# A change to a kernel

A Trainium2 kernel in raw Bass. Each change is traced through the code before it is run; then its result is given, and at the end why.

## The inputs

The reference program's inputs, by name, type and shape:

~~~text
x: float32 [16, 128, 128]
ctx_1024: float32 [16, 128, 128]
L0_attn_Wq: float32 [128, 128]
L0_attn_bq: float32 [128]
L0_attn_Wk: float32 [128, 128]
L0_attn_bk: float32 [128]
L0_attn_Wv: float32 [128, 128]
L0_attn_bv: float32 [128]
L0_attn_Wo: float32 [128, 128]
L0_attn_bo: float32 [128]
L0_xattn_Wq: float32 [128, 128]
L0_xattn_Wk: float32 [128, 128]
L0_xattn_Wv: float32 [128, 128]
L0_xattn_bv: float32 [128]
L0_xattn_Wo: float32 [128, 128]
L0_xattn_bo: float32 [128]
L0_ffn_router_w1: float32 [128, 128]
L0_ffn_router_w2: float32 [128, 16]
L0_ffn_w1: float32 [16, 128, 256]
L0_ffn_w2: float32 [16, 128, 256]
L0_ffn_w3: float32 [16, 256, 128]
~~~

## The kernel

This version passes the check below.

~~~python
import numpy as np
import concourse.bass as bass
from concourse import mybir
from contextlib import ExitStack
B, S, D = 16, 128, 128
H, HD = 16, 8
E, CAP, F = 16, 32, 256
HT = 4
NG = B // HT
MT = F // 128
EPS = 1e-5
SCALE = HD ** -0.5
MASKED = -1e30
RSQRT_MAGIC = 1597463007
NEWTON = 3
LOW_BITS = 12
C_ID, C_IOTA = 0, 128
C_END = C_IOTA + CAP
WQ, WK, WV, WO, XQ, XK, XV, XO, RW1 = range(9)
BV, BO, XBV, XBO = range(4)
def constants():
    c = np.zeros((128, C_END), np.float32)
    c[:, C_ID:C_ID + 128] = np.eye(128)
    p = np.arange(128)
    c[:, C_IOTA:C_IOTA + CAP] = np.arange(1, CAP + 1)
    own = np.zeros((128, HT), np.float32)
    own[p, (p // HD) % HT] = 1.0
    q, k = p[:, None], p[None, :]
    causal = np.where(k <= q, 0.0, MASKED)
    strict = np.where((k < q) | ((q == 0) & (k == 0)), 0.0, MASKED)
    return np.concatenate([c, own], 1), np.stack([np.eye(128), causal, strict], 1).astype(np.float32)
def decoder_kernel(nc, x, ctx_t, consts, masks, weights, bias_cols, bias_rows, rw2, expert_w, scratch, out):
    f32, f32r, bf16, i32 = mybir.dt.float32, mybir.dt.float32r, mybir.dt.bfloat16, mybir.dt.int32
    ALU, ACT, AX = mybir.AluOpType, mybir.ActivationFunctionType, mybir.AxisListType
    ctx = ExitStack()
    with ctx:
        def sb(name, shape, dt=f32):
            return ctx.enter_context(nc.sbuf_tensor(name, shape, dt))
        def ps(name, shape):
            return ctx.enter_context(nc.psum_tensor(name, shape, f32))
        def sem(name):
            return ctx.enter_context(nc.semaphore(name))
        resid = sb("resid", [128, B, 128])
        kv = sb("kv", [128, 4 * B * 128])
        q_parts = kv[:, 0:1024].rearrange("p (s t) -> p s t", s=2)
        k_parts = kv[:, 1024:2048].rearrange("p (s t) -> p s t", s=2)
        ctx_all = kv[:, 2048:4096].rearrange("p (g t) -> p g t", g=NG)
        vt = kv[:, 4096:6144].rearrange("p (b k) -> p b k", b=B)
        late = sb("late", [128, B * 4 * 128])
        q_stack = [sb(f"q_stack{b}", [128, 4, 128]) for b in range(HT)]
        k_stack = late[:, 0:4096].rearrange("p (r g b t) -> p r g b t", r=2, g=4, b=HT)
        work = sb("work", [128, 8192])
        cst = sb("cst", [128, C_END + HT])
        maskf = sb("maskf", [128, 3, 128])
        ident = cst[:, C_ID:C_ID + 128]
        iota = cst[:, C_IOTA:C_IOTA + CAP]
        own = cst[:, C_END:C_END + HT]
        ident_b = sb("ident_b", [128, 128], bf16)
        mask_b = [sb(f"mask_b{i}", [128, HT, 128], bf16) for i in range(2)]
        wt = sb("wt", [128, 9, 128])
        wo_own = [sb(f"wo_own{i}", [128, HT, 128]) for i in range(2)]
        bcol = sb("bcol", [128, 2])
        bq_scaled = sb("bq_scaled", [128, 1])
        brow = sb("brow", [128, 4, 128])
        table_in = sb("table_in", [128, 1])
        table_out = sb("table_out", [128, 6])
        rw2p = sb("rw2p", [128, 32])
        keys_bd = [sb(f"keys_bd{r}", [128, 4, HT, 128], f32r) for r in range(2)]
        values = [sb(f"values{r}", [128, 128]) for r in range(2)]
        probs = [work[:, 4096 + 1024 * u:5120 + 1024 * u].rearrange("p (h k) -> p h k", h=8) for u in (0, 1)]
        probs_t = [work[:, 6144 + 512 * i:6656 + 512 * i] for i in range(4)]
        neg_max = [sb(f"neg_max{u}", [128, 8]) for u in range(2)]
        sums = [sb(f"sums{r}", [128, H]) for r in range(2)]
        rec_small = sb("rec_small", [128, H])
        rec = [sb(f"rec{r}", [128, H, HD]) for r in range(2)]
        rec_t = [sb(f"rec_t{r}", [128, 128]) for r in range(2)]
        heads = [sb(f"heads{r}", [128, HT, 128]) for r in range(2)]
        bn6 = sb("bn6", [128, B, 6])
        mv = sb("mv", [128, B, 2])
        var = sb("var", [128, B])
        rs = sb("rs", [128, B])
        tmp = sb("tmp", [128, B])
        rsi = sb("rsi", [128, B], i32)
        normed4 = sb("normed4", [128, HT, 128])
        normed4_t = sb("normed4_t", [128, HT, 128])
        ctx4 = sb("ctx4", [128, HT, 128])
        lneg = sb("lneg", [128, NG])
        zsum = sb("zsum", [128, NG])
        top = sb("top", [128, NG, CAP])
        tsum = sb("tsum", [128, NG])
        ones = sb("ones", [128, NG, 128])
        def by_group(area, i):
            return area[:, 512 * i:512 * i + 512].rearrange("p (g t) -> p g t", g=NG)
        norm_t = [by_group(kv, g) for g in range(NG)]
        hid = [by_group(kv, NG + g) for g in range(NG)]
        probs_e, left, picked = [by_group(kv, 2 * NG + i) for i in range(3)]
        norm = work[:, 0:2048].rearrange("p (b d) -> p b d", b=B)
        place = [by_group(work, 4 + i) for i in range(2)]
        place_t = [by_group(work, 6 + i) for i in range(2)]
        sel = [sb(f"sel{r}", [128, E, CAP]) for r in range(3)]
        selw = [sb(f"selw{r}", [128, E, CAP]) for r in range(2)]
        scatter = late[:, :].rearrange("p (b m t) -> p b m t", b=B, m=4)
        exp_in = kv[:, :].rearrange("p (e b c) -> p e b c", e=E, b=B)
        exp_out = work[:, :].rearrange("p (b m d) -> p b m d", b=B, m=4)
        exp_out_g = work[:, :].rearrange("p (g b m d) -> p g b m d", g=NG, b=HT, m=4)
        ws = [sb(f"ws{r}", [128, 3 * F]) for r in range(4)]
        w1s = [w[:, 0:F] for w in ws]
        w2s = [w[:, F:2 * F] for w in ws]
        w3s = [w[:, 2 * F:3 * F].rearrange("p (m d) -> p m d", m=MT) for w in ws]
        gate_s = [sb(f"gate_s{m}", [128, 512]) for m in range(MT)]
        act_s = [sb(f"act_s{r}", [128, MT, 512]) for r in range(2)]
        y_s = [sb(f"y_s{r}", [128, NG, 128]) for r in range(2)]
        score_p = ps("score_p", [128, 4, HT, 128])
        turn_p = [ps(f"turn_p{i}", [128, HT, 128]) for i in range(2)]
        heads_p = ps("heads_p", [128, HT, 128])
        aux_p = ps("aux_p", [128, HT, 128])
        banks = [score_p[:, i] for i in range(4)] + [turn_p[0][:], turn_p[1][:], heads_p[:], aux_p[:]]
        s_x = [sem(f"s_x{g}") for g in range(NG)]
        s_const = sem("s_const")
        s_ctx = sem("s_ctx")
        s_ctx4 = sem("s_ctx4")
        s_dve_const = sem("s_dve_const")
        s_pool_const = sem("s_pool_const")
        s_stats = sem("s_stats")
        s_rs = sem("s_rs")
        s_n4 = sem("s_n4")
        s_n4t = sem("s_n4t")
        s_n4c = sem("s_n4c")
        s_qp = sem("s_qp")
        s_kp = sem("s_kp")
        s_vp = sem("s_vp")
        s_qk_out = sem("s_qk_out")
        s_split = sem("s_split")
        s_q_written = sem("s_q_written")
        s_k_written = sem("s_k_written")
        s_q_stack = [sem(f"s_q_stack{b}") for b in range(HT)]
        s_k_stack = sem("s_k_stack")
        s_v_out = sem("s_v_out")
        s_biased = sem("s_biased")
        s_keys = sem("s_keys")
        s_v = sem("s_v")
        s_scored = sem("s_scored")
        s_maxed = sem("s_maxed")
        s_exped = sem("s_exped")
        s_rec = sem("s_rec")
        s_rec_turned = sem("s_rec_turned")
        s_rec_copied = sem("s_rec_copied")
        s_turned = sem("s_turned")
        s_turn_copied = sem("s_turn_copied")
        s_turn3_copied = sem("s_turn3_copied")
        s_mixed = sem("s_mixed")
        s_heads = sem("s_heads")
        s_projected = sem("s_projected")
        s_added = sem("s_added")
        s_norm = sem("s_norm")
        s_norm3 = sem("s_norm3")
        s_norm_t = sem("s_norm_t")
        s_norm_tc = sem("s_norm_tc")
        s_hid = sem("s_hid")
        s_hid_s = sem("s_hid_s")
        s_logits = sem("s_logits")
        s_lmax = sem("s_lmax")
        s_lexp = sem("s_lexp")
        s_place = sem("s_place")
        s_place_t = sem("s_place_t")
        s_place_c = sem("s_place_c")
        s_sel = sem("s_sel")
        s_selw = sem("s_selw")
        s_gathered = sem("s_gathered")
        s_gat_copied = sem("s_gat_copied")
        s_scat = sem("s_scat")
        s_scat_copied = sem("s_scat_copied")
        s_w = [sem(f"s_w{r}") for r in range(4)]
        s_gate = sem("s_gate")
        s_value = sem("s_value")
        s_silu = sem("s_silu")
        s_act = sem("s_act")
        s_y = sem("s_y")
        s_yc = sem("s_yc")
        s_yd = [sem(f"s_yd{r}") for r in range(2)]
        s_comb = sem("s_comb")
        s_fin = sem("s_fin")
        s_out = sem("s_out")
        COMBINE_BANKS = (6, 7, 0, 1, 2, 3, 4, 5)
        turn_bank = (None, banks[1], banks[2], banks[4])
        hidden_bank = (banks[3], banks[1], banks[2], banks[5])
        logit_bank = (banks[0], banks[0], banks[0], banks[6])
        STACKED = 16 * 4
        CONSTS = 16 * 6
        block = ctx.enter_context(nc.Block())
        JOBS = 2 * B
        PREPS = JOBS // HT
        def at_least(n, least):
            return not isinstance(n, int) or n >= least
        def steps(engine, step, slot):
            step(0)
            with engine.Fori(1, 3) as k:
                step(k, SELF)
            step(3)
            step(4)
            with engine.Fori(5, 7) as k:
                step(k, CROSS)
            step(7)
            slot(JOBS, 0, PREPS)
            slot(JOBS + 1, 1, PREPS)
        SELF, CROSS = 0, 1
        KEYS, QUERIES, VALUES, TURN = range(4)
        def kind_of(n, kind):
            return kind if not isinstance(n, int) else SELF if n < B else CROSS
        def has_next(k):
            return not isinstance(k, int) or k < PREPS - 1
        def next_kind(k, kind):
            return kind if not isinstance(k, int) else SELF if k + 1 < NG else CROSS
        def batches_of(q, kind):
            return (q if kind == SELF else q - NG) * HT
        def batches_ahead(k, kind):
            return (k + 2) % NG * HT if isinstance(k, int) else ((2 if kind == SELF else 6) - k) * (B - HT)
        def parity(k, kind):
            return k % 2 if isinstance(k, int) else k * -1 + (2 if kind == SELF else 6)
        def next_parity(k, kind):
            return (k + 1) % 2 if isinstance(k, int) else k - (1 if kind == SELF else 5)
        def newton(vector, engine, cols):
            v, y, w = var[:, cols], rs[:, cols], tmp[:, cols]
            for i in range(NEWTON):
                if i > 0:
                    engine.drain()
                vector.tensor_tensor(w, y, y, ALU.mult)
                engine.drain()
                vector.tensor_tensor(w, w, v, ALU.mult)
                engine.drain()
                vector.tensor_scalar(w, w, -0.5, 1.5, ALU.mult, ALU.add)
                engine.drain()
                last = vector.tensor_tensor(y, y, w, ALU.mult)
            return last
        @block.sync
        def _(sp):
            for g in range(NG):
                sp.dma_start(resid[:, HT * g:HT * g + HT, :],
                             x[HT * g:HT * g + HT].rearrange("b s d -> s b d")).then_inc(s_x[g], 16)
                if g == 0:
                    sp.dma_start(cst[:], consts).then_inc(s_const, 16)
                    sp.dma_start(wt[:], weights).then_inc(s_const, 16)
                    sp.dma_start(maskf[:], masks).then_inc(s_const, 16)
                    sp.dma_start(bcol[:], bias_cols).then_inc(s_const, 16)
                    sp.dma_start(brow[:], bias_rows).then_inc(s_const, 16)
            sp.wait_ge(s_pool_const, 1)
            sp.dma_start(rw2p[:, 0:E], rw2).then_inc(s_const, 16)
            sp.dma_start(ctx_all, ctx_t).then_inc(s_ctx, 16)
            def write_parts(q, i):
                sp.wait_ge(s_split, q * 2 + i + 1)
                sp.dma_start(scratch[i], (k_parts, q_parts)[i]).then_inc((s_k_written, s_q_written)[i], 16)
            def stack_keys(q, r):
                if at_least(q, 2):
                    sp.wait_ge(s_keys, q * 4 - 4)
                sp.wait_ge(s_k_written, q * 16 + 16)
                for s in range(4):
                    sp.dma_start(k_stack[32 * s:32 * s + 32, r].rearrange("p g b t -> p g (b t)"),
                                 scratch[KEYS, :, (0, 1, 0, 1)[s], :].rearrange("(g p) t -> p g t", g=4)).then_inc(s_k_stack, 16)
            def stack_queries(q):
                sp.wait_ge(s_q_written, q * 16 + 16)
                for b in range(HT):
                    if at_least(q, 1):
                        sp.wait_ge(s_scored, (q * 4 + b) * 2 - 6)
                    for s in range(4):
                        sp.dma_start(q_stack[b][32 * s:32 * s + 32],
                                     scratch[QUERIES, :, (0, 0, 1, 1)[s], 128 * b:128 * b + 128]
                                     .rearrange("(g p) t -> p g t", g=4)).then_inc(s_q_stack[b], 16)
            def stack(q, r):
                write_parts(q, KEYS)
                stack_keys(q, r)
                write_parts(q, QUERIES)
                stack_queries(q)
            write_parts(0, KEYS)
            write_parts(0, QUERIES)
            stack_keys(0, 0)
            stack_queries(0)
            stack(1, 1)
            with sp.Fori(1, PREPS // 2) as q2:
                for r in range(2):
                    stack(q2 * 2 + r, r)
            def load(e, e4):
                sp.dma_start(ws[e4][:], expert_w[e]).then_inc(s_w[e4], 16)
            def spread(m, e4):
                sp.wait_ge(s_yc, m * 4 + e4 + 1)
                for b4 in range(HT):
                    dst = exp_out_g[CAP * e4:CAP * e4 + CAP, :, b4, m, :]
                    sp.dma_start(dst, y_s[e4 % 2][CAP * b4:CAP * b4 + CAP, :, :]).then_inc(s_yd[e4 % 2], 16)
            for e4 in range(4):
                load(e4, e4)
            with sp.Fori(0, E // 4 - 1) as m:
                for e4 in range(4):
                    sp.wait_ge(s_y, m * 4 + e4 + 1)
                    load(m * 4 + e4 + 4, e4)
                    spread(m, e4)
            for e4 in range(4):
                spread(E // 4 - 1, e4)
            for g in range(NG):
                sp.wait_ge(s_fin, NG + g + 1)
                sp.dma_start(out[HT * g:HT * g + HT].rearrange("b s d -> s b d"),
                             resid[:, HT * g:HT * g + HT, :]).then_inc(s_out, 16)
            sp.wait_ge(s_out, 16 * NG)
        @block.tensor
        def _(pe):
            pe.wait_ge(s_const, CONSTS)
            def piece(q, i, kind, bank):
                wq, wk, wv = (WQ, WK, WV) if kind == SELF else (XQ, XK, XV)
                source = normed4_t if kind == SELF else ctx4
                if i == TURN:
                    pe.wait_ge(s_n4, q + 1)
                    for b in range(HT):
                        last = nc.tensor.transpose(bank[:, b, :], normed4[:, b, :], ident)
                    last.then_inc(s_n4t, 1)
                elif i == QUERIES:
                    pe.wait_ge(s_n4c, q + 1)
                    nc.tensor.matmul(bank, wt[:, wq, :], normed4_t[:], start=True, stop=True).then_inc(s_qp, 1)
                elif i == KEYS:
                    if kind == CROSS:
                        pe.wait_ge(s_ctx4, q - NG + 1)
                    else:
                        pe.wait_ge(s_n4c, q + 1)
                    nc.tensor.matmul(bank, wt[:, wk, :], source[:], start=True, stop=True).then_inc(s_kp, 1)
                else:
                    for b in range(HT):
                        last = nc.tensor.matmul(bank[:, b, :], source[:, b, :], wt[:, wv, :], start=True, stop=True)
                    last.then_inc(s_vp, 1)
            for i, which in enumerate((TURN, KEYS, QUERIES, VALUES)):
                piece(0, which, SELF, banks[i])
            piece(1, TURN, SELF, aux_p[:])
            pe.wait_ge(s_dve_const, 1)
            def score(n, b, u, kind):
                if at_least(n, 1):
                    pe.wait_ge(s_exped, n * 2 + u - 1)
                elif u == 0:
                    pe.wait_ge(s_qk_out, 2)
                    pe.wait_ge(s_v_out, 1)
                if u == 0:
                    pe.wait_ge(s_keys, n + 1)
                    pe.wait_ge(s_q_stack[b], (n - b) * 16 + 64)
                for i in (2 * u, 2 * u + 1):
                    nc.tensor.matmul(score_p[:, i], ident_b[:], mask_b[kind][:], start=True, stop=False)
                    last = nc.tensor.matmul(score_p[:, i], q_stack[b][:, i, :].bitcast(f32r), keys_bd[b % 2][:, i, :, :],
                                            start=False, stop=True)
                last.then_inc(s_scored, 1)
            def turn(n, g):
                if g % 2 == 0:
                    pe.wait_ge(s_exped, n * 2 + g // 2 + 1)
                if g >= 2:
                    pe.wait_ge(s_turn_copied, n * 3 + g - 1)
                elif at_least(n, 1):
                    pe.wait_ge((s_turn_copied, s_turn3_copied)[g], (n * 3, n)[g])
                for j in range(HT):
                    last = nc.tensor.transpose(turn_p[g % 2][:, j, :], probs[g // 2][:, HT * (g % 2) + j, :], ident)
                last.then_inc(s_turned, 1)
            def mix(n, r, g):
                if g == 0:
                    pe.wait_ge(s_v, n + 1)
                    if at_least(n, 1):
                        pe.wait_ge(s_added, n)
                if g < 3:
                    pe.wait_ge(s_turn_copied, n * 3 + g + 1)
                else:
                    pe.wait_ge(s_turn3_copied, n + 1)
                rows = slice(32 * g, 32 * g + 32)
                last = nc.tensor.matmul(heads_p[rows], values[r][:, rows], probs_t[g], start=True, stop=True)
                if g == 3:
                    last.then_inc(s_mixed, 1)
            def turn_rec(n, r, b, k):
                pe.wait_ge(s_rec, n + 1)
                if b == 0 and not (isinstance(k, int) and k == PREPS):
                    pe.wait_ge(s_n4c, k + 2)
                elif not has_next(k):
                    pe.wait_ge(s_rec_copied, n)
                elif b == VALUES + 1:
                    pe.wait_ge(s_v_out, k + 2)
                else:
                    pe.wait_ge(s_qk_out, k * 2 + 2 + b)
                nc.tensor.transpose(aux_p[:, 0, :], rec[r][:].rearrange("p h i -> p (h i)"), ident).then_inc(s_rec_turned, 1)
            def project(n, r, kind):
                pe.wait_ge(s_heads, n + 1)
                for j in range(HT):
                    last = nc.tensor.matmul(heads_p[:, 0, :], heads[r][:, j, :], wo_own[kind][:, j, :],
                                            start=(j == 0), stop=(j == HT - 1))
                last.then_inc(s_projected, 1)
            def slot(n, b, k, kind=None):
                r = b % 2
                has, has1, has2 = not isinstance(n, int) or n < JOBS, at_least(n, 1) and (not isinstance(n, int) or n <= JOBS), at_least(n, 2)
                if has:
                    score(n, b, 0, kind_of(n, kind))
                if has2:
                    project(n - 2, r, kind_of(n - 2 if isinstance(n, int) else n, kind))
                if has1:
                    turn(n - 1, 0)
                    turn(n - 1, 1)
                    turn_rec(n - 1, 1 - r, b, k)
                if has:
                    score(n, b, 1, kind_of(n, kind))
                if has1:
                    mix(n - 1, 1 - r, 0)
                    mix(n - 1, 1 - r, 1)
                    turn(n - 1, 2)
                    turn(n - 1, 3)
                if has_next(k) and has:
                    if has1:
                        pe.wait_ge(s_rec_copied, n)
                    piece(k + 2 if b == TURN else k + 1, b, next_kind(k, kind), aux_p[:])
                if has1:
                    mix(n - 1, 1 - r, 2)
                    mix(n - 1, 1 - r, 3)
            def step(k, kind=None):
                for b in range(HT):
                    slot(k * HT + b, b, k, kind)
            steps(pe, step, slot)
            def turn_tokens(g):
                pe.wait_ge(*((s_norm, g) if g < NG - 1 else (s_norm3, 1)))
                for b in range(HT):
                    last = nc.tensor.transpose(turn_bank[g][:, b, :], norm[:, HT * g + b, :], ident)
                last.then_inc(s_norm_t, 1)
            def hidden(g):
                if g > 0:
                    pe.wait_ge(s_norm_tc, g)
                nc.tensor.matmul(hidden_bank[g], wt[:, RW1, :], (norm_t[g] if g else normed4_t[:]), start=True, stop=True).then_inc(s_hid, 1)
            def logits(g):
                pe.wait_ge(s_hid_s, g + 1)
                for b in range(HT):
                    last = nc.tensor.matmul(logit_bank[g][32 * b:32 * b + 32, g, :], rw2p[:], hid[g][:, b, :],
                                            start=True, stop=True)
                last.then_inc(s_logits, 1)
            pe.wait_ge(s_exped, JOBS * 2)
            hidden(0)
            for g in range(1, NG - 1):
                turn_tokens(g)
            for g in range(1, NG - 1):
                hidden(g)
            for g in range(NG - 1):
                logits(g)
            turn_tokens(NG - 1)
            hidden(NG - 1)
            logits(NG - 1)
            for i in range(2):
                pe.wait_ge(s_place, i + 1)
                for g in range(NG):
                    last = nc.tensor.transpose(banks[1 + i][:, g, :], place[i][:, g, :], ident)
                last.then_inc(s_place_t, 1)
            def gather(b):
                pe.wait_ge(s_sel, b + 1)
                if b >= 2:
                    pe.wait_ge(s_gat_copied, b - 1)
                nc.tensor.matmul(banks[4 + b % 2], norm[:, b, :], sel[b % 3][:], start=True, stop=True).then_inc(s_gathered, 1)
            pe.wait_ge(s_norm, 3)
            gather(0)
            for b in range(B):
                if b < B - 1:
                    gather(b + 1)
                pe.wait_ge(s_selw, b + 1)
                if b >= 2:
                    pe.wait_ge(s_scat_copied, b - 1)
                for m in range(4):
                    last = nc.tensor.transpose(banks[6 + b % 2][:, m, :], selw[b % 2][:, 4 * m:4 * m + 4, :], ident)
                last.then_inc(s_scat, 1)
            def gate_value(e, e4):
                pe.wait_ge(s_w[e4], (e - e4) * 4 + 16)
                for m in range(MT):
                    if not (isinstance(e, int) and e == 0):
                        pe.wait_ge(s_act, e * MT + m - 1)
                    cols = slice(128 * m, 128 * m + 128)
                    nc.tensor.matmul(banks[m], w1s[e4][:, cols], exp_in[:, e], start=True, stop=True).then_inc(s_gate, 1)
                    nc.tensor.matmul(banks[2 + m], w2s[e4][:, cols], exp_in[:, e], start=True, stop=True).then_inc(s_value, 1)
            def outputs(e, e4):
                r = e4 % 2
                pe.wait_ge(s_act, e * MT + MT)
                if not (isinstance(e, int) and e < 2):
                    pe.wait_ge(s_yc, e - 1)
                for g in range(NG):
                    for m in range(MT):
                        last = nc.tensor.matmul(banks[4 + r][:, g, :], act_s[r][:, m, 128 * g:128 * g + 128],
                                                w3s[e4][:, m, :], start=(m == 0), stop=(m == MT - 1))
                last.then_inc(s_y, 1)
            pe.wait_ge(s_gat_copied, B)
            gate_value(0, 0)
            for e4 in range(3):
                gate_value(e4 + 1, e4 + 1)
                outputs(e4, e4)
            with pe.Fori(1, E // 4) as m4:
                for e4 in range(4):
                    gate_value(m4 * 4 + e4, e4)
                    outputs(m4 * 4 + e4 - 1, (e4 + 3) % 4)
            outputs(E - 1, 3)
            def combine(g, bank, ms):
                for b in range(HT):
                    for m in ms:
                        last = nc.tensor.matmul(banks[bank][:, b, :], scatter[:, HT * g + b, m, :], exp_out[:, HT * g + b, m, :],
                                                start=(m == ms[0]), stop=(m == ms[-1]))
                last.then_inc(s_comb, 1)
            pe.wait_ge(s_act, E * MT)
            for r in range(2):
                pe.wait_ge(s_yd[r], 16 * HT * 6)
            pe.wait_ge(s_scat_copied, B)
            for g in range(NG):
                combine(g, COMBINE_BANKS[g], (0, 1, 2))
            for r in range(2):
                pe.wait_ge(s_yd[r], 16 * HT * 8)
            for g in range(NG):
                combine(g, COMBINE_BANKS[NG + g], (3,))
        @block.scalar
        def _(act):
            def load_table(i, function):
                nc.scalar.activation(table_out[:, i:i + 1], table_in[:], function)
            act.wait_ge(s_pool_const, 1)
            load_table(0, ACT.Exp)
            act.wait_ge(s_const, CONSTS)
            def piece(q, i, kind, bank):
                if i == TURN:
                    act.wait_ge(s_n4t, q + 1)
                    if at_least(q, 1):
                        act.wait_ge(s_qp, q)
                        act.wait_ge(s_vp, q)
                    nc.scalar.copy(normed4_t[:], bank).then_inc(s_n4c, 1)
                elif i in (QUERIES, KEYS):
                    done, stacked = ((s_kp, [s_k_stack]), (s_qp, s_q_stack))[i]
                    act.wait_ge(done, q + 1)
                    if at_least(q, 1):
                        for stack in stacked:
                            act.wait_ge(stack, q * STACKED)
                    to, bank = (k_parts, q_parts)[i][:, 1, :], bank.rearrange("p b t -> p (b t)")
                    if kind == SELF:
                        last = nc.scalar.activation(to, bank, ACT.Identity, bias=(bcol[:, 1:2], bq_scaled[:])[i],
                                                    scale=(1.0, SCALE)[i])
                    else:
                        last = nc.scalar.activation(to, bank, ACT.Copy, scale=(1.0, SCALE)[i])
                    last.then_inc(s_qk_out, 1)
            piece(0, TURN, SELF, banks[0])
            act.wait_ge(s_dve_const, 1)
            piece(0, KEYS, SELF, banks[1])
            piece(0, QUERIES, SELF, banks[2])
            piece(1, TURN, SELF, aux_p[:])
            def exps(n, r, u):
                act.wait_ge(s_maxed, n * 2 + u + 1)
                if at_least(n, 1):
                    act.wait_ge(s_turned, n * 4 + 2 * u - 2)
                if at_least(n, 2) and u == 0:
                    act.wait_ge(s_rec, n - 1)
                for h in range(8):
                    last = nc.scalar.activation(probs[u][:, h, :], score_p[:, 2 * u + h // HT, h % HT, :], ACT.Exp,
                                                bias=neg_max[u][:, h:h + 1], accum_out=sums[r][:, 8 * u + h:8 * u + h + 1])
                last.then_inc(s_exped, 1)
            def slot(n, b, k, kind=None):
                has = not isinstance(n, int) or n < JOBS
                has1 = at_least(n, 1) and (not isinstance(n, int) or n <= JOBS)
                if has:
                    exps(n, b % 2, 0)
                if at_least(n, 1) and (not isinstance(n, int) or n <= JOBS):
                    act.wait_ge(s_rec_turned, n)
                    if at_least(n, 3):
                        act.wait_ge(s_heads, n - 2)
                    nc.scalar.copy(rec_t[1 - b % 2][:], aux_p[:, 0, :]).then_inc(s_rec_copied, 1)
                if has1:
                    act.wait_ge(s_turned, n * 4)
                    nc.scalar.copy(probs_t[3], turn_p[1][:].rearrange("p a b -> p (a b)")).then_inc(s_turn3_copied, 1)
                if has:
                    exps(n, b % 2, 1)
                    if has_next(k) and b != VALUES:
                        piece(k + 2 if b == TURN else k + 1, b, next_kind(k, kind), aux_p[:])
            def step(k, kind=None):
                for b in range(HT):
                    slot(k * HT + b, b, k, kind)
            steps(act, step, slot)
            def copy_tokens(g):
                act.wait_ge(s_norm_t, g)
                nc.scalar.copy(norm_t[g], turn_bank[g]).then_inc(s_norm_tc, 1)
            def silu_hidden(g):
                act.wait_ge(s_hid, g + 1)
                nc.scalar.activation(hid[g], hidden_bank[g], ACT.Silu).then_inc(s_hid_s, 1)
            def exp_logits(g):
                act.wait_ge(s_lmax, 1 if g < NG - 1 else 2)
                nc.scalar.activation(probs_e[:, g, :], logit_bank[g][:, g, :], ACT.Exp, bias=lneg[:, g:g + 1],
                                     accum_out=zsum[:, g:g + 1]).then_inc(s_lexp, 1)
            load_table(1, ACT.Silu)
            for g in range(1, NG - 1):
                copy_tokens(g)
            for g in range(NG - 1):
                silu_hidden(g)
            load_table(2, ACT.Exp)
            for g in range(NG - 1):
                exp_logits(g)
            load_table(4, ACT.Silu)
            copy_tokens(NG - 1)
            silu_hidden(NG - 1)
            load_table(5, ACT.Exp)
            exp_logits(NG - 1)
            load_table(3, ACT.Silu)
            act.wait_ge(s_place_t, 2)
            nc.scalar.copy(place_t[1], banks[2]).then_inc(s_place_c, 1)
            with act.Fori(0, B // 2) as b2:
                for r in range(2):
                    act.wait_ge(s_gathered, b2 * 2 + r + 1)
                    nc.scalar.copy(exp_in[:, :, b2 * 2 + r, :],
                                   banks[4 + r].rearrange("p a b -> p (a b)").rearrange("p (e c) -> p e c", e=E)
                                   ).then_inc(s_gat_copied, 1)
            def silu(e):
                for m in range(MT):
                    act.wait_ge(s_gate, e * MT + m + 1)
                    if not (isinstance(e, int) and e == 0):
                        act.wait_ge(s_act, e * MT + m - 1)
                    nc.scalar.activation(gate_s[m][:], banks[m], ACT.Silu).then_inc(s_silu, 1)
            def copy_out(e, e4):
                act.wait_ge(s_y, e + 1)
                if not (isinstance(e, int) and e < 2):
                    act.wait_ge(s_yd[e4 % 2], (e - e4) * 8 * HT + 16 * HT * (e4 // 2))
                nc.scalar.copy(y_s[e4 % 2][:], banks[4 + e4 % 2]).then_inc(s_yc, 1)
            silu(0)
            for e4 in range(3):
                silu(e4 + 1)
                copy_out(e4, e4)
            with act.Fori(1, E // 4) as m4:
                for e4 in range(4):
                    silu(m4 * 4 + e4)
                    if e4 == 0:
                        act.wait_ge(s_y, m4 * 4)
                        act.wait_ge(s_yd[1], m4 * 32 * HT - 16 * HT)
                        nc.scalar.copy(y_s[1][:], banks[5]).then_inc(s_yc, 1)
                    else:
                        copy_out(m4 * 4 + e4 - 1, e4 - 1)
            copy_out(E - 1, 3)
        @block.gpsimd
        def _(pool):
            nc.gpsimd.memset(table_in[:], 0.0)
            nc.gpsimd.memset(rw2p[:], 0.0).then_inc(s_pool_const, 1)
            nc.gpsimd.memset(ones[:, :, 1:128], 1.0)
            nc.gpsimd.memset(ones[:, :, 0:1], 0.0).then_inc(s_pool_const, 1)
            def add_bias(q, kind):
                pool.wait_ge(s_n4, q + 1)
                group = resid[:, bass.ds(batches_of(q, kind), HT), :]
                row = brow[:, BO if kind == SELF else XBO, :].unsqueeze(1).broadcast_to([128, HT, 128])
                nc.gpsimd.tensor_tensor(group, group, row, ALU.add).then_inc(s_biased, 1)
            def fetch_keys(n, r, b, stacked, ring):
                pool.wait_ge(s_k_stack, stacked * STACKED)
                if at_least(n, 2):
                    pool.wait_ge(s_scored, n * 2 - 2)
                nc.gpsimd.tensor_tensor(keys_bd[r][:], k_stack[:, ring, :, b, :].unsqueeze(2).broadcast_to([128, 4, HT, 128]),
                                        own.unsqueeze(1).unsqueeze(3).broadcast_to([128, 4, HT, 128]), ALU.mult
                                        ).then_inc(s_keys, 1)
            def fetch_values(n, r, kind, k):
                pool.wait_ge(s_v_out, k + 1)
                if at_least(n, 2):
                    pool.wait_ge(s_mixed, n - 1)
                nc.gpsimd.tensor_copy(values[r][:], vt[:, n if kind == SELF else n - B, :]).then_inc(s_v, 1)
            pool.wait_ge(s_const, CONSTS)
            fetch_keys(0, 0, 0, 1, 0)
            add_bias(0, SELF)
            def step(k, kind=None):
                for b in range(HT):
                    n = k * HT + b
                    fetch_values(n, b % 2, kind_of(n, kind), k)
                    if b == 0 and has_next(k) and next_kind(k, kind) == CROSS:
                        group = ctx_all[:, bass.ds(k + 1 - NG, 1), :]
                        pool.wait_ge(s_ctx, 16)
                        nc.gpsimd.tensor_copy(ctx4[:].rearrange("p b t -> p (b t)").unsqueeze(1), group).then_inc(s_ctx4, 1)
                    if b < 3:
                        fetch_keys(n + 1, (b + 1) % 2, b + 1, k + 1, parity(k, kind))
                    elif has_next(k):
                        fetch_keys(n + 1, 0, 0, k + 2, next_parity(k, kind))
                    if b == 3 and not has_next(k):
                        pool.wait_ge(s_stats, k + 1)
                        newton(nc.gpsimd, pool, slice(0, 3 * HT)).then_inc(s_rs, 1)
                        pool.wait_ge(s_rs, PREPS)
                        for g in (1, 2, 0):
                            for i in range(HT * g, HT * g + HT):
                                last = nc.gpsimd.tensor_scalar(norm[:, i, :], resid[:, i, :], mv[:, i, 0:1], rs[:, i:i + 1],
                                                               ALU.subtract, ALU.mult)
                            last.then_inc(s_norm, 1)
                    if b == 1 and has_next(k):
                        pool.wait_ge(s_stats, k + 1)
                        newton(nc.gpsimd, pool, slice(0, HT)).then_inc(s_rs, 1)
                    if b == 3 and has_next(k):
                        add_bias(k + 1, next_kind(k, kind))
            def no_slot(n, b, k):
                pass
            steps(pool, step, no_slot)
            pool.wait_ge(s_place_c, 1)
            for b in range(B):
                pool.wait_ge(s_sel, b + 1)
                if b >= 2:
                    pool.wait_ge(s_scat, b - 1)
                weight = place_t[1][:, b // HT, 32 * (b % HT):32 * (b % HT) + E]
                nc.gpsimd.tensor_tensor(selw[b % 2][:], sel[b % 3][:], weight.unsqueeze(2).broadcast_to([128, E, CAP]),
                                        ALU.mult).then_inc(s_selw, 1)
        @block.vector
        def _(dve):
            def stats(first, col):
                for i in range(HT):
                    nc.vector.bn_stats(bn6[:, col + i, :], resid[:, first + i, :])
                dve.drain()
                for i in range(HT):
                    nc.vector.bn_aggr(mv[:, col + i, :], bn6[:, col + i, :])
            def first_guess(cols):
                v, i = var[:, cols], rsi[:, cols]
                dve.drain()
                nc.vector.tensor_scalar(v, mv[:, cols, 1], EPS, None, ALU.add)
                dve.drain()
                nc.vector.tensor_scalar(i, v.bitcast(i32), 1, None, ALU.logical_shift_right)
                dve.drain()
                return nc.vector.tensor_scalar(rs[:, cols].bitcast(i32), i, -1.0, float(RSQRT_MAGIC), ALU.mult, ALU.add)
            def rsqrt(cols):
                first_guess(cols)
                dve.drain()
                newton(nc.vector, dve, cols)
                dve.drain()
            def normalise(first, col, target=None, count=0):
                if not (isinstance(count, int) and count == 0):
                    dve.wait_ge(s_n4t, count)
                for b in range(HT):
                    last = nc.vector.tensor_scalar((normed4 if target is None else target)[:, b, :], resid[:, first + b, :], mv[:, bass.ds(col + b, 1), 0],
                                                   rs[:, bass.ds(col + b, 1)], ALU.subtract, ALU.mult)
                return last
            dve.wait_ge(s_x[0], 16)
            stats(0, 0)
            rsqrt(slice(0, HT))
            normalise(0, 0).then_inc(s_n4, 1)
            dve.wait_ge(s_const, CONSTS)
            nc.vector.tensor_copy(ident_b[:], maskf[:, 0, :])
            for i in range(2):
                nc.vector.tensor_copy(mask_b[i][:], maskf[:, 1 + i, :].unsqueeze(1).broadcast_to([128, HT, 128]))
            for i, w in enumerate((WO, XO)):
                last = nc.vector.tensor_tensor(wo_own[i][:], wt[:, w, :].unsqueeze(1).broadcast_to([128, HT, 128]),
                                               own.unsqueeze(2).broadcast_to([128, HT, 128]), ALU.mult)
            nc.vector.tensor_scalar(bq_scaled[:], bcol[:, 0:1], SCALE, None, ALU.mult).then_inc(s_dve_const, 1)
            def values_out(q, kind, bank):
                dve.wait_ge(s_vp, q + 1)
                row = brow[:, BV if kind == SELF else XBV, :].unsqueeze(1).broadcast_to([128, HT, 128])
                nc.vector.tensor_tensor(vt[:, bass.ds(batches_of(q, kind), HT), :], bank, row, ALU.add).then_inc(s_v_out, 1)
            def split(q, i):
                parts = (k_parts, q_parts)[i]
                dve.wait_ge(s_qk_out, q * 2 + i + 1)
                high, low = parts[:, 0, :], parts[:, 1, :]
                nc.vector.tensor_scalar(high.bitcast(i32), low.bitcast(i32), LOW_BITS, LOW_BITS,
                                        ALU.logical_shift_right, ALU.logical_shift_left)
                dve.drain()
                nc.vector.tensor_tensor(low, low, high, ALU.subtract).then_inc(s_split, 1)
            split(0, KEYS)
            split(0, QUERIES)
            values_out(0, SELF, banks[3])
            for g in range(1, NG):
                dve.wait_ge(s_x[g], 16)
            stats(HT, 0)
            rsqrt(slice(0, HT))
            normalise(HT, 0, count=1).then_inc(s_n4, 1)
            def maximum(n, u):
                dve.wait_ge(s_scored, n * 2 + u + 1)
                nc.vector.tensor_reduce(neg_max[u][:], score_p[:, 2 * u:2 * u + 2].rearrange("p a h k -> p (a h) k"),
                                        AX.X, ALU.max, negate=True).then_inc(s_maxed, 1)
            def copy_turned(n, g):
                dve.wait_ge(s_turned, n * 4 + g + 1)
                nc.vector.tensor_copy(probs_t[g], turn_p[g % 2][:].rearrange("p a b -> p (a b)")).then_inc(s_turn_copied, 1)
            def slot(n, b, k, kind=None):
                r = b % 2
                has, has1, has2 = not isinstance(n, int) or n < JOBS, at_least(n, 1) and (not isinstance(n, int) or n <= JOBS), at_least(n, 2)
                ahead = has and has_next(k)
                if has:
                    maximum(n, 0)
                if has1:
                    dve.wait_ge(s_exped, n * 2)
                    nc.vector.reciprocal(rec_small[:], sums[1 - r][:])
                    dve.drain()
                    if at_least(n, 3):
                        dve.wait_ge(s_rec_turned, n - 2)
                    nc.vector.tensor_copy(rec[1 - r][:], rec_small[:].unsqueeze(2).broadcast_to([128, H, HD])).then_inc(s_rec, 1)
                if has2:
                    batch = n - 2 if kind_of(n - 2 if isinstance(n, int) else n, kind) == SELF else n - 2 - B
                    if b == 2:
                        dve.wait_ge(s_biased, k + 1)
                    dve.wait_ge(s_projected, n - 1)
                    nc.vector.tensor_tensor(resid[:, batch, :], heads_p[:, 0, :], resid[:, batch, :], ALU.add).then_inc(s_added, 1)
                if ahead and b in (QUERIES + 1, KEYS + 1):
                    split(k + 1, b - 1)
                if has1:
                    copy_turned(n - 1, 0)
                    copy_turned(n - 1, 1)
                if has:
                    maximum(n, 1)
                if has1:
                    copy_turned(n - 1, 2)
                if ahead and b == VALUES:
                    values_out(k + 1, next_kind(k, kind), aux_p[:])
                if has1:
                    dve.wait_ge(s_rec_copied, n)
                    dve.wait_ge(s_mixed, n)
                    nc.vector.tensor_tensor(heads[1 - r][:], heads_p[:], rec_t[1 - r][:].unsqueeze(1).broadcast_to([128, HT, 128]),
                                            ALU.mult).then_inc(s_heads, 1)
                if ahead and b == 0:
                    stats(batches_ahead(k, kind), 0)
                    first_guess(slice(0, HT)).then_inc(s_stats, 1)
                if ahead and b == 2:
                    dve.wait_ge(s_rs, k + 1)
                    normalise(batches_ahead(k, kind), 0, count=k + 2).then_inc(s_n4, 1)
                if has and not has_next(k) and b < 3:
                    stats(b * HT, b * HT)
                    if b == 2:
                        first_guess(slice(0, 3 * HT)).then_inc(s_stats, 1)
            def step(k, kind=None):
                for b in range(HT):
                    slot(k * HT + b, b, k, kind)
            steps(dve, step, slot)
            dve.wait_ge(s_added, JOBS)
            stats(B - HT, B - HT)
            rsqrt(slice(B - HT, B))
            normalise(B - HT, B - HT, norm[:, B - HT:B]).then_inc(s_norm3, 1)
            def largest(groups):
                dve.wait_ge(s_logits, groups[-1] + 1)
                nc.vector.tensor_reduce(lneg[:, groups[0]:groups[-1] + 1], logit_bank[groups[0]][:, groups[0]:groups[-1] + 1, :],
                                        AX.X, ALU.max, negate=True).then_inc(s_lmax, 1)
                for i in range(CAP // 8):
                    source = probs_e if i == 0 else left
                    for g in groups:
                        if i == 0:
                            dve.wait_ge(s_lexp, g + 1)
                        nc.vector.max(top[:, g, 8 * i:8 * i + 8], source[:, g, :])
                    dve.drain()
                    for g in groups:
                        nc.vector.match_replace(left[:, g, :], top[:, g, 8 * i:8 * i + 8], source[:, g, :], -1.0)
                    dve.drain()
            largest(range(NG - 1))
            largest(range(NG - 1, NG))
            nc.vector.tensor_scalar(picked, left, 0.0, None, ALU.is_lt)
            nc.vector.reduce_sum(tsum[:], top[:], AX.X)
            dve.drain()
            dve.wait_ge(s_pool_const, 2)
            nc.vector.tensor_tensor_scan(left.rearrange("p g t -> p (g t)"), ones[:].rearrange("p g t -> p (g t)"),
                                         picked.rearrange("p g t -> p (g t)"), 0.0, ALU.mult, ALU.add)
            nc.vector.scalar_tensor_tensor(tsum[:], zsum[:], 1e-9, tsum[:], ALU.mult, ALU.add)
            dve.drain()
            nc.vector.tensor_tensor(place[0], left, picked, ALU.mult).then_inc(s_place, 1)
            nc.vector.reciprocal(tsum[:], tsum[:])
            dve.drain()
            for g in range(NG):
                last = nc.vector.scalar_tensor_tensor(place[1][:, g, :], probs_e[:, g, :], tsum[:, g:g + 1],
                                                      picked[:, g, :], ALU.mult, ALU.mult)
            last.then_inc(s_place, 1)
            dve.wait_ge(s_place_t, 1)
            nc.vector.tensor_copy(place_t[0], banks[1])
            dve.drain()
            def select(b):
                if b >= 3:
                    dve.wait_ge(s_selw, b - 2)
                    dve.wait_ge(s_gathered, b - 2)
                slots = place_t[0][:, b // HT, 32 * (b % HT):32 * (b % HT) + E]
                nc.vector.tensor_tensor(sel[b % 3][:], slots.unsqueeze(2).broadcast_to([128, E, CAP]),
                                        iota.unsqueeze(1).broadcast_to([128, E, CAP]), ALU.is_equal).then_inc(s_sel, 1)
            select(0)
            select(1)
            for b in range(B):
                if b < B - 2:
                    select(b + 2)
                dve.wait_ge(s_scat, b + 1)
                nc.vector.tensor_copy(scatter[:, b, :, :], banks[6 + b % 2]).then_inc(s_scat_copied, 1)
            def activate(e, r):
                for m in range(MT):
                    dve.wait_ge(s_silu, e * MT + m + 1)
                    dve.wait_ge(s_value, e * MT + m + 1)
                    if not (isinstance(e, int) and e < 2):
                        dve.wait_ge(s_y, e - 1)
                    nc.vector.tensor_tensor(act_s[r][:, m, :], gate_s[m][:], banks[2 + m].rearrange("p a b -> p (a b)"),
                                            ALU.mult).then_inc(s_act, 1)
            activate(0, 0)
            activate(1, 1)
            with dve.Fori(1, E // 2) as e2:
                for r in range(2):
                    activate(e2 * 2 + r, r)
            for i in range(2 * NG):
                dve.wait_ge(s_comb, i + 1)
                if i >= NG:
                    dve.wait_ge(s_fin, i - NG + 1)
                tokens = resid[:, HT * (i % NG):HT * (i % NG) + HT, :]
                nc.vector.tensor_tensor(tokens, banks[COMBINE_BANKS[i]], tokens, ALU.add).then_inc(s_fin, 1)
def kernel(x, ctx_1024, L0_attn_Wq, L0_attn_bq, L0_attn_Wk, L0_attn_bk, L0_attn_Wv, L0_attn_bv, L0_attn_Wo, L0_attn_bo,
           L0_xattn_Wq, L0_xattn_Wk, L0_xattn_Wv, L0_xattn_bv, L0_xattn_Wo, L0_xattn_bo,
           L0_ffn_router_w1, L0_ffn_router_w2, L0_ffn_w1, L0_ffn_w2, L0_ffn_w3):
    import concourse.bacc as bacc
    from concourse.bass_utils import run_bass_kernel_spmd
    consts, masks = constants()
    square = [L0_attn_Wq, L0_attn_Wk, L0_attn_Wv, L0_attn_Wo, L0_xattn_Wq, L0_xattn_Wk, L0_xattn_Wv, L0_xattn_Wo]
    weights = np.stack([np.asarray(w).T for w in square] + [np.asarray(L0_ffn_router_w1)], 1)
    rows = np.stack([np.asarray(r) for r in (L0_attn_bv, L0_attn_bo, L0_xattn_bv, L0_xattn_bo)])
    w3 = np.asarray(L0_ffn_w3).reshape(E, MT, 128, D).transpose(0, 2, 1, 3).reshape(E, 128, MT * D)
    expert_w = np.concatenate([np.asarray(L0_ffn_w1), np.asarray(L0_ffn_w2), w3], 2)
    arrays = {
        "x": np.asarray(x),
        "ctx_t": np.asarray(ctx_1024).reshape(NG, HT * S, D).transpose(2, 0, 1),
        "consts": consts,
        "masks": masks,
        "weights": weights,
        "bias_cols": np.stack([np.asarray(L0_attn_bq), np.asarray(L0_attn_bk)], 1),
        "bias_rows": np.broadcast_to(rows, (128, 4, 128)),
        "rw2": np.asarray(L0_ffn_router_w2),
        "expert_w": expert_w,
    }
    arrays = {k: np.ascontiguousarray(v) for k, v in arrays.items()}
    nc = bacc.Bacc("TRN2", target_bir_lowering=False, num_devices=1)
    aps = {k: nc.dram_tensor(k, v.shape, mybir.dt.from_np(v.dtype), kind="ExternalInput").ap() for k, v in arrays.items()}
    out = nc.dram_tensor("out", (B, S, D), mybir.dt.float32, kind="ExternalOutput").ap()
    scratch = nc.dram_tensor("scratch", (2, 128, 2, HT * S), mybir.dt.float32, kind="Internal").ap()
    decoder_kernel(nc, **aps, scratch=scratch, out=out)
    return run_bass_kernel_spmd(nc, [arrays], core_ids=[0]).results[0]["out"]
~~~

## The check

Each version is built for the chip and then run in the instruction-level simulator with its race detector on. The run must end, and the outputs must be finite and agree with the reference within bounds. A version can fail by a data race, a semaphore race, a deadlock, NaN or inf, wrong values, a read of memory that it has not written, or a refusal by the build. The simulator fills memory that was never written with NaN and refuses most reads of bytes that still belong to an earlier tile.

## Change 1, to the kernel above

~~~diff
--- before.py
+++ after.py
@@ -668,7 +668,7 @@
                                 last = nc.gpsimd.tensor_scalar(norm[:, i, :], resid[:, i, :], mv[:, i, 0:1], rs[:, i:i + 1],
                                                                ALU.subtract, ALU.mult)
                             last.then_inc(s_norm, 1)
-                    if b == 1 and has_next(k):
+                    if b == 2 and has_next(k):
                         pool.wait_ge(s_stats, k + 1)
                         newton(nc.gpsimd, pool, slice(0, HT)).then_inc(s_rs, 1)
                     if b == 3 and has_next(k):
@@ -781,15 +781,16 @@
                     copy_turned(n - 1, 2)
                 if ahead and b == VALUES:
                     values_out(k + 1, next_kind(k, kind), aux_p[:])
+                if ahead and b == 0:
+                    stats(batches_ahead(k, kind), 0)
+                if ahead and b == 1:
+                    first_guess(slice(0, HT)).then_inc(s_stats, 1)
                 if has1:
                     dve.wait_ge(s_rec_copied, n)
                     dve.wait_ge(s_mixed, n)
                     nc.vector.tensor_tensor(heads[1 - r][:], heads_p[:], rec_t[1 - r][:].unsqueeze(1).broadcast_to([128, HT, 128]),
                                             ALU.mult).then_inc(s_heads, 1)
-                if ahead and b == 0:
-                    stats(batches_ahead(k, kind), 0)
-                    first_guess(slice(0, HT)).then_inc(s_stats, 1)
-                if ahead and b == 2:
+                if ahead and b == 3:
                     dve.wait_ge(s_rs, k + 1)
                     normalise(batches_ahead(k, kind), 0, count=k + 2).then_inc(s_n4, 1)
                 if has and not has_next(k) and b < 3:
~~~

### Trace

1. The diff in order.
   - Pool `step`: `newton(nc.gpsimd, ...)` on `var`, `rs`, `tmp` columns 0..3, with its wait on `s_stats` and increment of `s_rs`, moves from b == 1 to b == 2.
   - DVE `slot`: `stats(...)` on `bn6` and `mv` stays at b == 0 but now precedes the `heads` multiply.
   - DVE `slot`: `first_guess` (`var`, `rsi`, `rs`; increments `s_stats`) moves from b == 0 to b == 1, also before `heads`.
   - DVE `slot`: `normalise` (waits `s_rs`, `s_n4t`; writes `normed4`; increments `s_n4`) moves from b == 2 to b == 3, still after `heads`.

2. Pool's newton. In step 0, DVE raises `s_stats` to 1 in slot 1, and Pool waits `pool.wait_ge(s_stats, k + 1)` = 1 in its b == 2. Pool's earlier work there is `fetch_values(2, ...)`, which needs `s_mixed` >= 1, and `fetch_keys(3, ...)`, which needs `s_scored` >= 4. Does DVE slot 1 need something Pool issues after newton? `first_guess` comes before the `heads` waits, and the slot's other waits (`s_scored`, `s_exped`, `s_turned`) lead to keys and values for jobs 0 to 2, which Pool fetches before newton. In the middle step k = 4 the numbers are `s_stats` 5 and Pool's wait 5. No cycle lies here.

3. The split of `stats` and `first_guess`. `mv` is written in slot b == 0 and read by `first_guess` in b == 1, and that function starts with `dve.drain()`. Could the next step's `stats` overwrite `mv` while a normalise reads it? Both are on the in-order DVE queue, and between b == 3's normalise and the next b == 0 stats stand a maximum, a reciprocal with a drain, and copies. Could `first_guess` overwrite `rs` under Pool's newton? DVE waited `s_rs` >= k + 1 before the previous normalise, so that newton is complete. The data side closes.

4. The residual rows read by `stats`. At k = 2 (SELF), `batches_ahead` gives (2 - 2) * 12 = 0, so group 0 is read; jobs 0 to 3 were added by DVE in slots 2 to 5, well before slot 8. Pool's bias for group 0 was ordered by `dve.wait_ge(s_biased, k + 1)` at b == 2. The move ahead of `heads` alters none of that.

5. The normalise. Who needs its `s_n4` increment, and when? The prologue raises `s_n4` to 2. Step k raises it to k + 3. In PE's slot with b == TURN (3), `piece(k + 2, TURN, ...)` runs `pe.wait_ge(s_n4, q + 1)`, so for k = 0 it needs 3. That is slot n = 3, the same slot in which DVE now produces the 3.

6. Order inside PE slot 3: score(3,0), project(1), turn(2,0), turn(2,1), turn_rec(2), score(3,1), mix(2,0), mix(2,1), turn(2,2), turn(2,3), then `piece(2, TURN, ...)`, and only afterwards mix(2,2) and mix(2,3). The increment `last.then_inc(s_mixed, 1)` is attached to g == 3, so `s_mixed` goes from 2 to 3 after the piece.

7. Order inside DVE slot 3: after maximum(3,1) and copy_turned(2,2), the `has1` block waits `s_rec_copied` >= 3 and `dve.wait_ge(s_mixed, n)` = 3, and then writes `heads`. Only after that comes `if ahead and b == 3` with normalise. Can another mix supply the third `s_mixed`? Mixes of jobs 0 and 1 give 2 in PE slots 1 and 2; the third is mix(2,3), behind the PE wait. Can another instruction raise `s_n4` to 3? The prologue has two increments, and the remaining producer is this normalise.

8. The cycle is therefore: PE holds at `s_n4` >= 3 before mix(2,3), while DVE holds at `s_mixed` >= 3 before the normalise. Each waits on its own sequence in program order, and the Trainium skill's overview gives each engine its own instruction stream, synchronised only through semaphores. The reorder window that page "TensorE: Matmul & The Clock Gate" describes pulls only LDWEIGHTS ahead; matmuls stay in order, so mix(2,3) cannot overtake the transposes. With the old placement at b == 2, the normalise ran in DVE slot 2 after `s_mixed` >= 2, which PE slot 2 supplies without needing `s_n4` >= 3.

9. Do slots 0 to 2 reach that point? Slot 0 has no `has1` work. In slots 1 and 2, PE's pieces KEYS and QUERIES wait on `s_n4c` >= 2 for q = 1, supplied by the prologue's piece(1, TURN) and ACT's copy of it. `s_x`, the constants and the splits are unchanged. The stop is reached at n = 3 in the first step.

10. Weighing: no race or bad value appears in steps 2 to 4, and the wait cycle at slot 3 holds on every schedule. The forecast is a hang, with PE on `s_n4` and DVE on `s_mixed`, before any output is written.

Verdict before the run: it deadlocks (chance of passing: 2 in 100).

### Result

The version deadlocked.

~~~text
DeadlockException: Deadlock detected!
simulate(): machine quiescent with 22 timeline(s) still parked — deadlock:
  Core 0: DVE waits for PE, PE waits for DVE.
  The program has branches, so an instruction said to be still to come may never run.
  Core 0: DVE is stuck at I-4314 (TensorTensor, kernel.py:791): s_mixed (Sem139) is 2 and must be >= 3. PE I-658 (Matmult, kernel.py:364) would add 1, but comes 5 instructions after I-651, where PE is stuck; 21 more instructions would add to it.
  Core 0: PE is stuck at I-651 (Matmult, kernel.py:311): s_n4 (Sem111) is 2 and must be >= 3. DVE I-4320 (TensorScalarPtr, kernel.py:712) would add 1, but comes 5 instructions after I-4314, where DVE is stuck; 4 more instructions would add to it.
  Core
~~~

## Trying a fix

Step 8's cycle, at the slot of step 9: DVE's I-4314 is the `heads` multiply held at `s_mixed` 2 of 3, and PE's I-651 is `piece(2, TURN, ...)` held at `s_n4` 2 of 3. Normalise must precede the `heads` waits, staying at b == 3.

~~~diff
--- before.py
+++ after.py
@@ -786,4 +786,7 @@
                 if ahead and b == 1:
                     first_guess(slice(0, HT)).then_inc(s_stats, 1)
+                if ahead and b == 3:
+                    dve.wait_ge(s_rs, k + 1)
+                    normalise(batches_ahead(k, kind), 0, count=k + 2).then_inc(s_n4, 1)
                 if has1:
                     dve.wait_ge(s_rec_copied, n)
@@ -791,7 +794,4 @@
                     nc.vector.tensor_tensor(heads[1 - r][:], heads_p[:], rec_t[1 - r][:].unsqueeze(1).broadcast_to([128, HT, 128]),
                                             ALU.mult).then_inc(s_heads, 1)
-                if ahead and b == 3:
-                    dve.wait_ge(s_rs, k + 1)
-                    normalise(batches_ahead(k, kind), 0, count=k + 2).then_inc(s_n4, 1)
                 if has and not has_next(k) and b < 3:
                     stats(b * HT, b * HT)
~~~

At b == 3 the normalise now needs only `s_rs` >= k + 1, from Pool's b == 2 newton after DVE's b == 1 guess, and `s_n4t` >= k + 2, from the previous step's transposes. Neither needs the current slot's mix, so `s_n4` reaches k + 3, PE passes the piece, and `s_mixed` follows. No count or buffer changes. The remaining risk is a hidden ordering fault in the moved Pool newton; the counts up to k = 6 close. Chance of passing: 92 in 100.

The patched version passed the check.

The run confirms that the wait cycle is gone and no second fault shows; the patched version was not run on a chip. The patch cures the fault and gives up `normalise` after `heads`: at b == 3 `heads` now follows the `s_rs` wait. "must precede" is too strong: PE's TURN piece could instead follow `mix(n - 1, 1 - r, 3)` (not run). "needs only" covers the waits of `normalise` itself; the waits ahead of it in the slot, the last on `s_turned` for `copy_turned(n - 1, 2)`, are met by work that stands ahead of PE's TURN piece. "from the previous step's transposes": at k = 0 they are the prologue's.

## Why change 1 failed

A wait holds back everything later on its engine, so a producer must not stand behind a wait that its consumer's engine satisfies only after the consumer's own wait. The rule comes from the code and the message. Before the change, `normalise` ran one slot earlier, where the same `heads` wait asked only for a mix that PE had no cause to withhold. The Trainium skill's page on hangs names unsatisfiable semaphore waits as a cause, so a chip would hang too (not run).

The trace in hindsight. The forecast before the first run was right. Steps 5 to 8 decided it.

Step 9 is false where it says "In slots 1 and 2, PE's pieces KEYS and QUERIES wait": with `KEYS, QUERIES, VALUES, TURN = range(4)` they run in slots 0 and 1, and slot 2 runs VALUES, which has no `s_n4c` wait. The conclusion stands.

Step 2's list of slot 1's other waits is incomplete: `split(k + 1, KEYS)` also waits on `s_qk_out` there. That count comes from the KEYS pieces of slot 0 on PE and ACT, which need nothing that Pool issues after newton, so no cycle arises there.

The failing run settles that slots 0 to 2 are passed. The patched version keeps the Pool move and the split of `stats` and `first_guess`, which supports the conclusions of steps 2 to 4 in the simulator.

To carry over. When a producer moves later in its engine's program, compare the waits now ahead of it with the consumer's place in the program of its engine. Check that no wait ahead of the producer needs something the consumer's engine issues after its own wait.
